# A change to a kernel

A Trainium2 kernel in raw Bass. Each change is traced through the code before it is run; then its result is given, and at the end why.

## The inputs

From the reference program:

~~~python
kernel_name = 'mk_xattn_ffn_d1_seqx_r2_6bf6b0'
~~~

The reference program's inputs, by name, type and shape:

~~~text
x: float32 [32, 512, 512]
ctx_1024: float32 [32, 512, 512]
L0_ffn_W_exp: float32 [512, 2048]
L0_ffn_b_exp: float32 [2048]
L0_ffn_up_weights: float32 [11, 1024, 2, 2]
L0_ffn_up_bias: float32 [2048]
L0_ffn_down_weights: float32 [11, 1024, 2, 2]
L0_ffn_W_con: float32 [2048, 512]
L0_ffn_b_con: float32 [512]
L0_ffn_down_bias: float32 [512]
~~~

## The kernel

This version passes the check below. Parts that the changes do not touch are left out, as marked.

~~~python
import concourse.bass as bass
from concourse import mybir
from contextlib import ExitStack
def xattn_ffn_program(nc, x_in, ctx_in, w_exp, b_exp, up_w, up_bias, down_w, w_con, b_con, down_bias, out):
    f32 = mybir.dt.float32
    f32r = mybir.dt.float32r
    i32 = mybir.dt.int32
    ALU = mybir.AluOpType
    ACT = mybir.ActivationFunctionType
    P = 128
    B, S, D = x_in.shape
    H = w_exp.shape[1]
    KD = D // P
    KH = H // P
    LOW = 7
    HIGH = up_w.shape[0] - LOW
    PAIRS = KH // 2
    E = P // KH
    R = P // E
    G = 4
    Q = 32
    J = 4
# ... lines 23 to 31 left out
    NX = 16
# ... lines 33 to 51 left out
    x_rows, ctx_rows, out_rows = token_rows(x_in), token_rows(ctx_in), token_rows(out)
    w1_dram = nc.dram_tensor("w1_products", (PER, P, 4 * P), f32, kind="Internal").ap()
    up_dram = nc.dram_tensor("up_low_folded", (KH, P, D), f32, kind="Internal").ap()
    w2_dram = nc.dram_tensor("w2_split", (NP, P, 2, 2, D), f32, kind="Internal").ap()
    es = ExitStack()
    with es:
        def sb(name, shape, dt=f32, stack=es):
            return stack.enter_context(nc.sbuf_tensor(name, shape, dt))
        def sem(name):
            return es.enter_context(nc.semaphore(name))
        fold = ExitStack()
        wexp = sb("wexp", [P, KD, H], stack=fold)
        WT = sb("WT", [P, KH, D], stack=fold)
        wcon = sb("wcon", [P, KH, D], stack=fold)
        Z = sb("Z", [P, KH, D], stack=fold)
        HX = sb("HX", [P, 2, R, P], stack=fold)
        LX = sb("LX", [P, 2, KH, P], stack=fold)
        half = sb("half", [P, KH * P // 2], stack=fold)
        sel = sb("sel", [P, HIGH + 2, 2, P], stack=fold)
# ... lines 71 to 80 left out
        sel_parts = sb("sel_parts", [P, 2, 2, P], f32r, stack=over)
        top_sel = sb("top_sel", [P, 4, 2, P], f32r, stack=over)
# ... lines 83 to 103 left out
        xs = [sb("x0", [P, 2 * J, D]), xs1]
        kv = sb("kv", [P, J, D])
# ... lines 106 to 108 left out
        ident = sb("ident", [P, P])
        scr = sb("scr", [P, 8 * P])
        carry = sb("carry", [P, D // Q])
# ... lines 112 to 124 left out
        hc_up = scr[:, 0:HIGH * PAIRS * 4].rearrange("p (s m e) -> p s m e", s=HIGH, m=PAIRS)
        same_e = scr[:, 128:128 + E]
# ... lines 127 to 130 left out
        high_half = scr[:, 640:640 + R * KH // 2]
        high_full = scr[:, 768:768 + R * KH]
# ... lines 133 to 135 left out
        def rank_major(a):
            return a.rearrange("p (e r) -> p r e", e=E)
        def flat(a):
            return a.rearrange("p a b -> p (a b)")
        low_src = [flat(Z[:, 0:8, :]), flat(wcon[:, 8:16, :])]
        low_parts = [csrc_a[:, :], csrc_b[:, :]]
        low_rows = [a.rearrange("k (s n) -> k s n", s=2)
                    for a in (Z[0:KH, 8, 0:4 * P], flat(LX[:, 1, 0:4, :])[0:KH])]
        low_lanes = [flat(a)[0:KH, 0:6 * P].rearrange("k (n m) -> k n m", m=P)
# ... lines 145 to 152 stand in the diff
        ps_ya = ps[4:8]
        end_bank = (ps_yb, ps_a, ps_c, ps_b)
        ps_f = ps[5:8]
        low_loaded = [sem("low_up_loaded"), sem("low_dn_loaded")]
        top_loaded = [sem("top_up_loaded"), sem("top_dn_loaded")]
        coef_loaded = sem("coef_loaded")
# ... lines 159 to 163 left out
        ctx_loaded = [sem("ctxa_loaded"), sem("ctxb_loaded")]
        out_stored = sem("out_stored")
        last_stored = sem("last_stored")
        ident_zero = sem("ident_zero")
        ident_ready = sem("ident_ready")
        sel_zero = sem("sel_zero")
        sel_ready = sem("sel_ready")
        const_ready = sem("const_ready")
# ... lines 172 to 178 stand in the diff
        coef_spread = sem("coef_spread")
        path_product = sem("path_product")
        low_matrix_ready = sem("low_matrix_ready")
        high_matrix_ready = sem("high_matrix_ready")
        yb_step = sem("yb_step")
# ... lines 184 to 187 left out
        fold_made = sem("fold_made")
        fold_kept = {"act": sem("fold_kept_act"), "dve": sem("fold_kept_dve")}
# ... lines 190 to 192 left out
        bias_row_ready = sem("bias_row_ready")
        high_loaded = [sem("high_up_loaded"), sem("high_dn_loaded")]
        HIGH_LOADS = KH - 1
# ... lines 196 to 198 left out
        top_sel_ready = sem("top_sel_ready")
        sel_padded = sem("sel_padded")
# ... lines 201 to 205 left out
        w1_stored = [[sem(f"w1_stored{i}_{g}") for g in range(len(GROUPS))] for i in range(2)]
# ... lines 207 to 275 left out
        kept_count, kept_so_far = [], {"act": 0, "dve": 0}
        for _, _, who in FOLD:
            who = "dve" if who == "split" else who
            kept_so_far[who] += 1
            kept_count.append((who, kept_so_far[who]))
        def wait_kept(eng, kind, i):
            who, count = kept_count[fold_at(kind, i)]
            eng.wait_ge(fold_kept[who], count)
        def fold_at(kind, i):
            return [(a, b) for a, b, _ in FOLD].index((kind, i))
        def src_place(stage):
            n = 4 * KH << stage
            return (P // 2) >> stage, n - 4 * KH, n
        LOW_PLACE = [(0, 448), (0, 384), (0, 256), (0, 0), (1, 0), (2, 0)]
        HIGH_PLACE = [(4, 448), (4, 384), (4, 256), (4, 0)]
        LOWS = LOW - 1
        WHOLE = range(2)
        PARTED = range(LOWS - 2, LOWS)
        PARTS = len(PARTED) + 1
        PLAIN = range(len(WHOLE), PARTED[0])
        def low_part(dn, stage, lane):
            rows, off, n = src_place(stage)
            return low_parts[dn][lane:lane + rows, off:off + n].rearrange("q (b x) -> q b x", b=2)
        def low_whole(dn, stage):
            rows, off, n = src_place(stage)
# ... lines 301 to 308 left out
        UP_DONE = LOWS + HIGH
# ... lines 310 to 402 left out
        def load_lanes(eng, weights, dn):
            eng.dma_start(low_rows[dn], weights[0:len(WHOLE)].rearrange("s (k n) a b -> k s (n a b)", k=KH))\
               .then_inc(low_loaded[dn], NX)
        def load_stages(eng, weights, dn, stages):
            for stage in stages:
                rows, off, n = src_place(stage)
                src = weights[stage].rearrange("(k q l) a b -> q k (l a b)", k=KH, q=rows)
                eng.dma_start(low_src[dn][0:rows, off:off + n].rearrange("q (k n) -> q k n", k=KH), src)\
                  .then_inc(low_loaded[dn], NX)
        LOW_LOADS = 1 + LOWS - len(WHOLE)
# ... lines 413 to 415 left out
        def load_high(eng, weights, dn):
            for b in range(HIGH):
                rows, off, n = src_place(b)
                top = KH >> (b + 1)
                src = weights[LOW + b].rearrange("(i l e n) x y -> i e l (n x y)", i=top, e=E, n=R)
                dst = high_src[dn][0:rows, off:off + n].rearrange("q (l n) -> q l n", l=1 << b)
                for i in range(top):
                    eng.dma_start(dst[i * E:(i + 1) * E], src[i]).then_inc(high_loaded[dn], NX)
        def store_last_row(eng, j, groups):
            end = U - 1
            eng.wait_ge(yb_out, end * (NP * J) + ((NP - 1) * J + j + 1))
            for g in groups:
                eng.dma_start(out_rows[g, end * 2 + 1][:, j, :], xs[end % 2][Q * g:Q * g + Q, J + j, :])\
                  .then_inc(out_stored, NX)
        turned_out = kv[:, :, :].rearrange("p j d -> p (j d)").rearrange("p (c q n) -> p c q n", q=G, n=P)
        def move_xT(eng, h, q, moved):
            for g in range(G):
                eng.dma_start(raw[Q * q:Q * q + Q, h, :, g * P:(g + 1) * P],
                              turned_out[Q * g:Q * g + Q, :, q, :]).then_inc(moved, NX)
        @block.sync
        def _(sp):
            def load_tokens(dst, h, rows, t, loaded):
                for g in range(G):
                    sp.dma_start(dst[Q * g:Q * g + Q, J * h:J * h + J, :], rows[g, t]).then_inc(loaded, NX)
            wexp_src = w_exp.rearrange("(c p) h -> p c h", p=P)
            def load_wexp(q):
# ... lines 442 to 452 stand in the diff
                sp.wait_ge(fold_kept[who], count)
                sp.dma_start(up_dram[k], Z[:, k, :]).then_inc(up_stored, NX)
                if k == 7:
                    load_tokens(raw[:, 1, :, :], 0, ctx_rows, 1, ctx_loaded[1])
                if k == 11:
                    load_top(sp, down_w, 1)
            up_src = up_dram.rearrange("k (e r) d -> (k e) (r d)", e=E)
            sp.wait_ge(up_stored, KH * NX)
            for q in range(len(Z_PARTS) - 1):
                cols = slice(Z_PARTS[q] * D, Z_PARTS[q + 1] * D)
                sp.dma_start(flat(Z[:, :, :])[:, cols], up_src[:, cols]).then_inc(z_loaded[q], NX)
            load_tokens(xs[0], 1, x_rows, 1, x_loaded[1])
            wcon_src = w_con.rearrange("(k e r) d -> (k e) (r d)", e=E, r=R)
            sp.wait_ge(coef_spread, spread_count(1, LOWS - 1))
            for part in range(2):
                cols = slice(part * R * D // 2, (part + 1) * R * D // 2)
                sp.dma_start(flat(wcon[:, :, :])[:, cols], wcon_src[:, cols]).then_inc(wcon_loaded[part], NX)
# ... lines 470 to 485 left out
            def store_w2(i):
                k = W2_ORDER[i]
                who, count = kept_count[fold_at("low_dn", i)]
                sp.wait_ge(fold_kept[who], count)
                to, src = w2_dram[k % NP, :, k // NP], w2_slot(i)
                if W2_USE[i][0] != W2_APART:
                    to, src = to.rearrange("p a d -> p (a d)"), src.rearrange("p a d -> p (a d)")
                sp.dma_start(to, src.bitcast(f32)).then_inc(w2_stored[W2_USE[i][0]], NX)
# ... lines 494 to 520 left out
            def load_x(u, par):
                wait(sp, out_stored, (u - 1) * (2 * G * NX))
                for h in range(2):
                    load_tokens(xs[par], h, x_rows, u * 2 + h, x_loaded[h])
            def body(u, par, first, last):
                go = not last
                for p in range(NP):
# ... lines 528 to 530 left out
                    for m in range(NM):
# ... lines 532 to 538 left out
                        if first and p == 0 and m == 4:
                            sp.wait_ge(fold_made, fold_at("tokens", 2 * J - 1) + 1)
# ... lines 541 to 549 left out
                        if go and p == int(first) and m == (2 if first else NM - 1):
                            sp.wait_ge(xlo_ready, (u + 1) * NM)
                            load_tokens(raw[:, 1, :, :], 0, ctx_rows, u * 2 + 3, ctx_loaded[1])
# ... lines 553 to 559 left out
                        if go and p == 4 and m < G:
# ... lines 561 to 564 left out
                    if go and p == NP - 2:
                        sp.wait_ge(xn_turned, turned_by(2 * u + 3, J))
                        for q in range(G):
# ... lines 568 to 574 left out
                store_last_row(sp, j, (0, 1))
            sp.wait_ge(out_stored, end * (2 * G * NX) + J * G * NX)
            sp.wait_ge(last_stored, G * NX)
        @block.gpsimd
        def _(pool):
            nc.gpsimd.memset(ident[:, :], 0.0).then_inc(ident_zero, 1)
# ... lines 581 to 593 stand in the diff
                    v = sel[0:E * top, b, bit, :].rearrange("q (i t l e) -> q i t l e", t=2, l=1 << b, e=E)[:, :, bit]
                    nc.gpsimd.affine_select(out=v, in_=v, compare_op=ALU.not_equal, fill=1.0, base=0,
                                            pattern=[[-E, top], [0, 1 << b], [-1, E]], channel_multiplier=1)\
# ... lines 597 to 619 stand in the diff
            nc.gpsimd.tensor_tensor(out=bias_row[:, :], in0=bias_row[:, :], in1=bias_tmp, op=ALU.add)\
                .then_inc(bias_row_ready, 1)
            def high_matrix(dn):
                pool.wait_ge(path_product, ALL_DONE if dn else UP_DONE)
                pool.wait_ge(mask_ready, 1)
                if dn:
                    pool.wait_ge(coef_spread, ALL_DONE)
                nc.gpsimd.tensor_tensor(
                    out=HX[:, dn, :, :].rearrange("p r (k e) -> p r k e", e=E),
                    in0=high_full.rearrange("p (r k) -> p r k", r=R).unsqueeze(3).to_broadcast([P, R, KH, E]),
                    in1=same_e.unsqueeze(1).unsqueeze(1).to_broadcast([P, R, KH, E]), op=ALU.mult)\
                    .then_inc(high_matrix_ready, 1)
# ... lines 632 to 637 left out
            def rstd_gated(t, js=range(J)):
                for j in js:
                    pool.wait_ge(mean2_ready, t * J + (j + 1))
                    nc.gpsimd.tensor_tensor(out=ve2[:, j:j + 1], in0=mv2[:, j, 1:2], in1=eps[:, j:j + 1], op=ALU.add)\
                        .then_inc(eps2_added, 1)
                    pool.wait_ge(eps2_added, t * J + (j + 1))
                    nc.gpsimd.tensor_tensor(out=rstd2[:, j:j + 1], in0=ve2[:, j:j + 1], in1=neg_half[:, j:j + 1],
                                            op=ALU.pow).then_inc(rstd2_ready, 1)
# ... lines 646 to 650 left out
            def weight_sums(n):
# ... lines 652 to 655 left out
                s2, s1, s3, s4 = (stmp[:, n % 2, i, :] for i in range(4))
                wait(pool, w1_lo, (n - 1) * NG)
                nc.gpsimd.tensor_tensor(out=s1, in0=a21, in1=a22, op=ALU.add).then_inc(wsum_ready, 1)
                pool.wait_ge(wsum_ready, 4 * n + 1)
                nc.gpsimd.tensor_tensor(out=s2, in0=s1, in1=a11, op=ALU.subtract).then_inc(wsum_ready, 1)
# ... lines 661 to 674 stand in the diff
            weight_sums(0)
            weight_sums(1)
            weight_sums(2)
            weight_sums(3)
            rstd_gated(1, (0,))
            weight_sums(4)
            rstd_gated(1, (1, 2))
            weight_sums(5)
            rstd_gated(1, (3,))
            weight_sums(6)
            weight_sums(7)
            pool.wait_ge(bias_row_ready, 1)
            add_bias(1, 1, xs[0], (0, 1))
            add_bias(1, 1, xs[0], (2, 3))
# ... lines 689 to 695 left out
            for bit in range(HIGH):
                v = yb.rearrange("p (h s l) -> p h s l", s=2, l=1 << bit)
                c = hc_up[:, bit, :, :].rearrange("p (h l) e -> p h l e", l=1 << bit)
                tt = ybt.rearrange("p e (h l) -> p e h l", l=1 << bit)
# ... lines 700 to 710 left out
            add_bias(0, 0, xs[0])
            def body(u, x):
                for h in range(2):
                    rstd_rows(u * 2 + h)
                    rstd_gated(u * 2 + h)
                    add_bias(u * 2 + h, h, x)
            for u in range(1, U):
                body(u, xs[u % 2])
            end = U - 1
            pool.wait_ge(ya_out, U * J)
            for g in range(G):
                pool.dma_start(out_rows[g, end * 2], xs[end % 2][Q * g:Q * g + Q, 0:J, :]).then_inc(last_stored, NX)
        @block.scalar
        def _(act):
# ... lines 725 to 730 stand in the diff
                n = fold_at(kind, i)
                bank = ps_f[n % 3]
                if kind == "low_dn":
                    act.wait_ge(fold_made, n + 1)
                    w2_space_free(act, i)
                    act.activation(w2_slot(i)[:, 0, :], bank[:, :], ACT.Copy).then_inc(hi_split, 1)
                    if i % 2:
                        act.wait_ge(hi_taken, i // 2 + 1)
                        act.activation(w2_slot(i - 1)[:, 1, :], ps_f[(n - 1) % 3][:, :], ACT.Copy)\
                           .then_inc(fold_kept["act"], 1)
                elif FOLD[n][2] == "act":
                    act.wait_ge(fold_made, n + 1)
                    act.activation(*kept(kind, i, bank), ACT.Copy).then_inc(fold_kept["act"], 1)
            def square(u, h):
                act.wait_ge(ctx_loaded[h], (u + 1) * (G * NX))
                act.activation(ctx_rows_of(h), ctx_rows_of(h), ACT.Square).then_inc(squared, 1)
            def coefs_hi(dn, stage):
                act.wait_ge(low_loaded[dn], LOW_LOADS * NX)
                act.wait_ge(parts_zeroed[dn], 1)
                act.activation(low_part(dn, stage, 0), low_whole(dn, stage), ACT.Copy).then_inc(coef_hi, 1)
            def weights_hi(n, groups=range(NG)):
                if n == 0:
                    wait_kept(act, "high_up", R - 1)
                if n == 1:
                    act.wait_ge(top_spread, 2 * TOPS)
                for g in groups:
                    if g == 2:
                        act.wait_ge(wsum_ready, 4 * n + 4)
                    stored, count = w1_store_of(n, g)
                    wait(act, stored, count * NX)
                    act.activation(w1_stage(n, g)[:, :, 0, :], w1_group(n, g), ACT.Copy).then_inc(w1_hi, 1)
            def tokens_hi(u, m, first):
# ... lines 763 to 776 left out
                act.activation(xop[:, XPOS[m], 0, :, :], x_source(m), ACT.Copy).then_inc(xhi_ready, 1)
            def top_hi(dn):
                act.wait_ge(top_loaded[dn], NX)
                act.wait_ge(top_zeroed, dn + 1)
                act.activation(top_part(dn, 0), top_whole(dn), ACT.Copy).then_inc(coef_hi, 1)
            act.wait_ge(ident_ready, 1)
# ... lines 783 to 803 stand in the diff
                fold_step("low_up", k)
                if k in WT_LAST:
# ... lines 806 to 818 stand in the diff
                if r == 6:
                    act.wait_ge(coef_spread, ALL_DONE)
                    act.activation(neg_ident[:, :], ident[:, :], ACT.Copy, scale=-1.0).then_inc(neg_ident_ready, 1)
            for q in range(R // 4):
                fold_step("turn_high", q)
# ... lines 824 to 828 left out
            act.wait_ge(high_matrix_ready, 2)
            act.activation(rank_matrix.rearrange("p (r e) -> p r e", e=E), rank_major(ident[:, :]), ACT.Copy)\
# ... lines 831 to 845 left out
            for r in range(13, R):
# ... lines 847 to 879 left out
            def body(u, par, first, last):
                def copy(p, i, bank, m):
                    act.wait_ge(m_done, u * PER + (p * NM + m + 1))
                    act.activation(st[:, i, :], bank[:, :], ACT.Copy).then_inc(copied, 1)
# ... lines 884 to 893 left out
                def round_g(p, q, n):
# ... lines 895 to 897 left out
                    act.activation(ghi[:, p % 2, q, :], g32[:, q, :], ACT.Copy).then_inc(ghi_ready, 1)
                for p in range(NP):
# ... lines 900 to 914 left out
                    if first and p == 0:
# ... lines 916 to 924 left out
                        act.activation(gelu_bias[:, :], ps_yb[:, 0:KH], ACT.Copy).then_inc(gelu_bias_ready, 1)
# ... lines 926 to 935 left out
                    if first and p == 1:
                        square(u + 1, 0)
# ... lines 938 to 943 left out
                    if p == 0 and not first and not last:
                        square(u + 1, 0)
                    if p == 1 and not first and not last:
                        square(u + 1, 1)
# ... lines 948 to 958 left out
                        round_g(p, 3, 4)
                    if ahead:
                        tokens_hi(u + 1, 5, False)
            supers(act, body)
            for j in range(J):
# ... lines 964 to 970 stand in the diff
            nc.vector.memset(keep[:, :], -1).then_inc(const_base, 1)
            nc.vector.memset(carry[:, :], 0.0).then_inc(carry_saved, 1)
            nc.vector.memset(top_parts[0].bitcast(f32), 0.0).then_inc(top_zeroed, 1)
            def spread_view(a, first, stage, outer):
                order = "p (o a l) -> p o a l"
                if not first and stage in WHOLE:
                    order = "p (l a o) -> p o a l"
                if not first and stage >= PARTED[0]:
                    order = "p (o l a) -> p o a l"
                return a.rearrange(order, o=outer, a=2, l=1 << stage)
            def path_products(dn, first, stages, places, full, spare, outer):
                prev = None
                for stage in range(stages):
# ... lines 984 to 986 left out
                    if stage == PARTED[0] and not dn and not first:
                        top_lo(0)
                    dve.wait_ge(coef_spread, spread_count(dn, first + max(stage, PARTED[0] - 1)))
# ... lines 990 to 992 left out
                    else:
                        dve.wait_ge(path_product, spreads(dn, first + stage - 1))
# ... lines 995 to 1000 left out
                    last.then_inc(path_product, 1)
                    prev = cur
            def lane_rows(dn):
                dve.wait_ge(low_loaded[dn], LOW_LOADS * NX)
                for stage in WHOLE:
                    n = 1 << stage
                    src = low_rows[dn][:, stage, :].rearrange("k (q n b) -> k n q b", n=2 * n, b=2)
                    to = low_lanes[dn][:, 2 * n - 2:4 * n - 2, :].rearrange("k n (q b m) -> k n q b m", b=2, m=n)
                    for m in range(n):
                        nc.vector.tensor_copy(to[:, :, :, :, m], src).then_inc(lanes_ready, 1)
# ... lines 1011 to 1025 left out
            def top_products(dn):
                dve.wait_ge(path_product, spreads(dn, LOWS - 1))
# ... lines 1028 to 1040 left out
            def high_products(dn):
                if dn:
                    dve.wait_ge(high_matrix_ready, 1)
                path_products(dn, LOWS, HIGH, HIGH_PLACE, high_full, high_half, R)
            def fold_step(kind, i):
                n = fold_at(kind, i)
                bank = ps_f[n % 3]
                if kind == "low_dn":
# ... lines 1049 to 1051 left out
                    nc.vector.tensor_tensor(out=w2_slot(i)[:, 1, :], in0=bank[:, :], in1=w2_slot(i)[:, 0, :].bitcast(f32),
                                            op=ALU.subtract).then_inc(fold_kept["dve"], 1)
                elif FOLD[n][2] == "dve":
                    dve.wait_ge(fold_made, n + 1)
                    nc.vector.tensor_copy(*kept(kind, i, bank)).then_inc(fold_kept["dve"], 1)
# ... lines 1057 to 1062 left out
            def scan_chunk(t, h, j):
                n = t * J + j
                rows = ctx_rows_of(h)[:, j, :]
                if j == 0:
                    dve.wait_ge(squared, t + 1)
                if j or t <= 2:
                    wait(dve, gate_turned, n)
                else:
                    dve.wait_ge(xn_turned, turned_by(t, 0))
                nc.vector.transpose(kvT[:, :, :].rearrange("p b i -> p (b i)"), rows).then_inc(kv_turned, 1)
                dve.wait_ge(kv_turned, n + 1)
                dve.wait_ge(carry_saved, n + 1)
                nc.vector.scalar_tensor_tensor(out=kvT[:, :, 0], in0=carry[:, :], scalar=DECAY, in1=kvT[:, :, 0],
                                               op0=ALU.mult, op1=ALU.add).then_inc(carry_added, 1)
                dve.wait_ge(carry_added, n + 1)
                flat = kvT[:, :, :].rearrange("p b i -> p (b i)")
                nc.vector.tensor_tensor_scan(out=flat, data0=decay[:, :], data1=flat, initial=0.0,
                                             op0=ALU.mult, op1=ALU.add).then_inc(scanned, 1)
                dve.wait_ge(scanned, n + 1)
                if j < J - 1:
                    nc.vector.tensor_copy(carry[:, :], kvT[:, :, Q - 1]).then_inc(carry_saved, 1)
                else:
                    nc.vector.tensor_scalar(carry[:, :].bitcast(i32), kvT[:, :, Q - 1].bitcast(i32),
                                            keep[:, bass.ds(t, 1)], None, ALU.bitwise_and).then_inc(carry_saved, 1)
                nc.vector.transpose(rows, flat).then_inc(gate_turned, 1)
# ... lines 1088 to 1092 left out
            def stats1(u, h, x, js, means=True):
                t = u * 2 + h
                if js[0] == 0:
                    dve.wait_ge(x_loaded[h], (u + 1) * (G * NX))
# ... lines 1097 to 1100 left out
            def gate(t, h, x, j):
                n = t * J + j
                c = J * h + j
                rows = ctx_rows_of(h)[:, j, :]
                if j == 0:
                    dve.wait_ge(rstd1_ready, t + 1)
                    dve.wait_ge(gate_turned, t * J + J)
                    dve.wait_ge(mean1_ready, t * J + J)
                nc.vector.scalar_tensor_tensor(out=rows, in0=x[:, c, :], scalar=mv1[:, j, 0:1], in1=rows,
                                               op0=ALU.subtract, op1=ALU.mult).then_inc(gated, 1)
                dve.wait_ge(gated, n + 1)
                nc.vector.scalar_tensor_tensor(out=x[:, c, :], in0=rows, scalar=rstd1[:, j:j + 1],
                                               in1=x[:, c, :], op0=ALU.mult, op1=ALU.add).then_inc(x1_ready, 1)
                dve.wait_ge(x1_ready, n + 1)
                nc.vector.bn_stats(st2[:, j, :], x[:, c, :]).then_inc(stats2_done, 1)
                dve.wait_ge(stats2_done, n + 1)
                nc.vector.memset(wait_pad[:, j:j + 1], 0.0)
                nc.vector.bn_aggr(mv2[:, j, :], st2[:, j, :]).then_inc(mean2_ready, 1)
            def normalise(u, h, x, j):
# ... lines 1120 to 1124 left out
                if u == 0:
# ... lines 1126 to 1128 left out
                    if h:
                        dve.wait_ge(fold_made, fold_at("tokens", j) + 1)
# ... lines 1131 to 1165 left out
            low_products(0)
            top_products(0)
            dve.wait_ge(const_base, 2)
            nc.vector.memset(decay[:, :].rearrange("p (b i) -> p b i", i=Q)[:, :, 0:1], 0.0).then_inc(const_ready, 1)
            nc.vector.memset(keep[:, STEPS_PER_BATCH - 1:T:STEPS_PER_BATCH], 0).then_inc(const_ready, 1)
# ... lines 1171 to 1194 stand in the diff
            for j in range(J):
                normalise(0, 0, xs[0], j)
            scan_chunk(1, 1, 0)
            scan_chunk(1, 1, 1)
            weights_lo(0)
            scan_chunk(1, 1, 2)
            weights_lo(1)
            scan_chunk(1, 1, 3)
            gate(1, 1, xs[0], 0)
            weights_lo(2)
            gate(1, 1, xs[0], 1)
            gate(1, 1, xs[0], 2)
            weights_lo(3)
            gate(1, 1, xs[0], 3)
            weights_lo(4)
            normalise(0, 1, xs[0], 0)
            normalise(0, 1, xs[0], 1)
            weights_lo(5)
            normalise(0, 1, xs[0], 2)
            normalise(0, 1, xs[0], 3)
# ... lines 1215 to 1250 left out
            def body(u, par, first, last):
# ... lines 1252 to 1270 left out
                for p in range(NP):
# ... lines 1272 to 1356 left out
                    if go and p == 2:
                        gate(ta, 0, nxt, 0 if first else 1)
# ... lines 1359 to 1362 left out
                    if go and p == 4:
                        scan_chunk(tb, 1, 2)
                    if go and p == 5:
                        gate(tb, 1, nxt, 2)
# ... lines 1367 to 1373 left out
            x_end = xs[end % 2]
# ... lines 1375 to 1390 left out
            for j in range(J):
                finish_end(j)
            for j in range(J):
                add_b_end(j)
        @block.tensor
# ... lines 1396 to 1408 stand in the diff
                    n = 2 << stage
                    for i in range(n):
                        at = col + i * KH
                        last = nc.tensor.matmul(ps[bank][:, at:at + KH], low_lanes[dn][:, n - 2 + i, :], ident[0:KH, 0:KH],
                                                start=True, stop=True)
                    last.then_inc(coef_spread, 1)
                def parted_spread(place, stage):
                    rows, off, n = src_place(stage)
                    bank = place[0]
                    for c in range(n // 1024):
                        for bit in range(2):
                            at = off + bit * (n // 2) + c * 512
                            last = nc.tensor.matmul(ps[bank + c][:, :], sel_parts[:, stage - PARTED[0], bit, :],
                                                    low_parts[dn][:, at:at + 512],
                                                    start=(bit == 0), stop=(bit == 1))
                    last.then_inc(coef_spread, 1)
                def top(cs):
                    pe.wait_ge(top_sel_ready, 4)
                    pe.wait_ge(coef_lo, dn * PARTS + PARTS)
                    for c in cs:
                        if dn:
                            pe.wait_ge(path_product, spreads(dn, LOWS - 1))
                        elif TOP_FREED[c] is not None:
                            pe.wait_ge(path_product, spreads(dn, TOP_FREED[c]))
                        for bit in range(2):
                            last = nc.tensor.matmul(ps[TOP_PLACE[dn][c]][:, :], top_sel[:, c, bit, :],
                                                    top_parts[dn][:, bit * 512:(bit + 1) * 512],
                                                    start=(bit == 0), stop=(bit == 1))
                        last.then_inc(top_spread, 1)
                def low(stages):
                    pe.wait_ge(low_loaded[dn], LOW_LOADS * NX)
                    for stage in stages:
                        if dn:
                            pe.wait_ge(path_product, max(stage, 3) + 1)
                        if stage in WHOLE:
                            pe.wait_ge(lanes_ready, 3 * dn + 2 * stage + 1)
# ... lines 1445 to 1463 stand in the diff
                bank = ps_f[n % 3]
                if n >= 3:
                    who, count = kept_count[n - 3]
                    pe.wait_ge(fold_kept[who], count)
                if kind == "low_up":
                    nc.tensor.matmul(bank[:, :], LX[:, 0, i, :], WT[:, i, :], start=True, stop=True)\
                        .then_inc(fold_made, 1)
                    return
                if kind == "bcol":
                    pe.wait_ge(bias_rows_loaded, 2 * NX)
                    nc.tensor.transpose(bank[:, 0:2 * KH], bias_rows, ident[0:2 * KH, 0:2 * KH]).then_inc(fold_made, 1)
                    return
                if kind == "bias_low":
# ... lines 1477 to 1479 left out
                    last.then_inc(fold_made, 1)
                    return
                if kind == "low_dn":
                    k = W2_ORDER[i]
                    wait_kept(pe, "back", k)
                    nc.tensor.matmul(bank[:, :], LX[:, 1, k, :], wcon[:, k, :], start=True, stop=True)\
                        .then_inc(fold_made, 1)
                    if i % 2:
                        pe.wait_ge(neg_ident_ready, 1)
                        pe.wait_ge(hi_split, i)
                        nc.tensor.matmul(ps_f[(n - 1) % 3][:, :], neg_ident[:, :], w2_slot(i - 1)[:, 0, :],
# ... lines 1491 to 1494 left out
                for c in range(4):
                    o = bank[:, c * P:(c + 1) * P]
                    block_c = slice(c * P, (c + 1) * P)
                    if kind == "WT":
                        last = nc.tensor.transpose(o, wexp[:, c, i * P:(i + 1) * P], ident[:, :])
                    elif kind == "high_up":
                        last = nc.tensor.matmul(o, Z[:, i, block_c], HX[:, 0, i, :], start=True, stop=True)
                    elif kind == "turn_high":
                        last = nc.tensor.transpose(o, HX[:, 1, 4 * i + c, :], ident[:, :])
                    elif kind == "high_dn":
                        last = nc.tensor.matmul(o, wcon[:, i, block_c], HX[:, 1, i, :], start=True, stop=True)
                    elif kind == "turn_low":
                        last = nc.tensor.transpose(o, LX[:, 1, 4 * i + c, :], ident[:, :])
                    elif kind == "tokens":
                        last = nc.tensor.transpose(o, kv[:, i % J, block_c], ident[:, :])
# ... lines 1510 to 1517 stand in the diff
                    pe.wait_ge(wexp_loaded[k // 4], NX)
                if k == 3:
                    spread_low(PLAIN)
                if k == 5:
                    spread_low(PARTED)
# ... lines 1523 to 1528 left out
                fold_step("WT", k)
            pe.wait_ge(low_matrix_ready, 1)
            for k in range(KH):
                wait_kept(pe, "WT", k)
                fold_step("low_up", k)
                if k in WT_LAST:
                    pe.wait_ge(wexp_loaded[3], NX)
# ... lines 1536 to 1551 stand in the diff
                fold_step("turn_high", q)
            pe.wait_ge(low_matrix_ready, 2)
            for q in range(KH // 4):
                fold_step("turn_low", q)
            for r in range(R):
                if r % (R // 2) == 0:
                    pe.wait_ge(wcon_loaded[r // (R // 2)], NX)
# ... lines 1559 to 1562 left out
                if r == R - 4:
# ... lines 1564 to 1567 left out
            wait_kept(pe, "high_dn", R - 2)
            wait_kept(pe, "high_dn", R - 1)
# ... lines 1570 to 1702 left out
def kernel(**inputs):
# ... lines 1704 to 1713 left out
    shape = inputs['x'].shape
# ... lines 1715 to 1718 left out
~~~

## The check

Each version is built for the chip and then run in the instruction-level simulator with its race detector on. The run must end, and the outputs must be finite and agree with the reference within bounds. A version can fail by a data race, a semaphore race, a deadlock, NaN or inf, wrong values, a read of memory that it has not written, or a refusal by the build. The simulator fills memory that was never written with NaN and refuses most reads of bytes that still belong to an earlier tile.

## Change 1, to the kernel above

~~~diff
--- before.py
+++ after.py
@@ -145,8 +145,8 @@
                      for a in (Z[:, 14:16, :], wcon[:, 0:2, :])]
         top_src = [flat(Z[:, 10:12, :]), flat(WT[:, 8:10, :])]
         top_parts = [parts_up[:, :], csrc_a[:, 8 * P:16 * P]]
-        top_choice = flat(HX[:, 0, 0:8, :]).rearrange("p (o b m) -> p o b m", o=4, b=2)
-        part_choice = flat(HX[:, 0, 8:12, :]).rearrange("p (s b m) -> p s b m", s=2, b=2)
+        dense_high = [flat(HX[:, 0, 0:8, :]), flat(WT[:, 0:2, :])]
+        dense_low = [(Z[:, 15, 2 * P:4 * P], Z[:, 9, :]), (WT[:, 2, 0:2 * P], WT[:, 3, :])]
         high_src = [flat(HX[:, 1, 0:8, :]), flat(HX[:, 1, 8:16, :])]
         ps = [es.enter_context(nc.psum_tensor(f"ps{i}", [P, 512], f32)) for i in range(8)]
         ps_a, ps_b, ps_c, ps_yb = ps[0:4]
@@ -172,7 +172,9 @@
         const_base = sem("const_base")
         neg_ready = sem("neg_ready")
         mask_ready = sem("mask_ready")
-        sel_rounded = sem("sel_rounded")
+        part_sel_ready = sem("part_sel_ready")
+        dense_low_ready = [sem("dense_low_up_ready"), sem("dense_low_dn_ready")]
+        dense_high_ready = [sem("dense_high_up_ready"), sem("dense_high_dn_ready")]
         parts_zeroed = [sem("parts_up_zeroed"), sem("parts_dn_zeroed")]
         coef_hi = sem("coef_hi")
         coef_lo = sem("coef_lo")
@@ -442,11 +444,9 @@
                 part = slice(q * H // 4, (q + 1) * H // 4)
                 sp.dma_start(wexp[:, :, part], wexp_src[:, :, part]).then_inc(wexp_loaded[q], NX)
             load_stages(sp, up_w, 0, reversed(PARTED))
-            for q in range(3):
+            for q in range(4):
                 load_wexp(q)
             load_high(sp, up_w, 0)
-            load_tokens(kv, 0, ctx_rows, 0, ctx_loaded[0])
-            load_wexp(3)
             load_tokens(xs[0], 0, x_rows, 0, x_loaded[0])
             for k in range(KH):
                 who, count = kept_count[fold_at("low_up", k)]
@@ -581,13 +581,20 @@
             pool.wait_ge(ident_zero, 1)
             nc.gpsimd.affine_select(out=ident[:, :], in_=ident[:, :], compare_op=ALU.not_equal, fill=1.0, base=0,
                                     pattern=[[-1, P]], channel_multiplier=1).then_inc(ident_ready, 1)
-            def choose(a, stage):
+            def choose(a, stage, ready):
                 rows = (P // 2) >> stage
                 for bit in range(2):
                     v = a[0:rows, bit, :].rearrange("q (a b) -> q a b", b=1 << stage)
-                    nc.gpsimd.affine_select(out=v, in_=v, compare_op=ALU.not_equal, fill=1.0, base=bit,
+                    nc.gpsimd.affine_select(out=v, in_=v.bitcast(f32), compare_op=ALU.not_equal, fill=1.0, base=bit,
                                             pattern=[[-1, P >> stage], [0, 1 << stage]], channel_multiplier=2)\
-                        .then_inc(sel_ready, 1)
+                        .then_inc(ready, 1)
+            def lay_dense(dst, src, order, ready):
+                half_n = dst.shape[1] // 2
+                v = src.rearrange(order, o=KH, a=2, b=2)
+                for bit in range(2):
+                    to = dst[:, bit * half_n:(bit + 1) * half_n]
+                    nc.gpsimd.tensor_copy(to.rearrange("q (o a l) -> q o a l", o=v.shape[1], a=2), v[:, :, :, :, bit])\
+                        .then_inc(ready, 1)
             def choose_high(b):
                 top = KH >> (b + 1)
                 for bit in range(2):
@@ -597,23 +604,42 @@
                         .then_inc(sel_ready, 1)
             nc.gpsimd.memset(sel_parts[:, :, :, :].bitcast(f32), 0.0).then_inc(sel_padded, 1)
             nc.gpsimd.memset(top_sel[:, :, :, :].bitcast(f32), 0.0).then_inc(sel_padded, 1)
+            pool.wait_ge(sel_padded, 2)
+            for stage in reversed(PARTED):
+                for lane in (0, Q):
+                    choose(sel_parts[lane:lane + Q, stage - PARTED[0]], stage, part_sel_ready)
+            for lane in (0, Q):
+                v = top_sel[lane:lane + Q].rearrange("q o b (h m) -> q o b h m", h=2)
+                for bit in range(2):
+                    nc.gpsimd.affine_select(out=v[:, :, bit, bit, :], in_=v[:, :, bit, bit, :].bitcast(f32),
+                                            compare_op=ALU.not_equal, fill=1.0, base=0,
+                                            pattern=[[-1, 4], [0, P // 2]], channel_multiplier=1)\
+                        .then_inc(top_sel_ready, 1)
+            pool.wait_ge(part_sel_ready, 4 * len(PARTED))
+            pool.wait_ge(top_sel_ready, 4)
             pool.wait_ge(sel_zero, 1)
-            for stage in reversed(PARTED):
-                choose(part_choice[:, stage - PARTED[0]], stage)
-            v = top_choice[0:Q].rearrange("q o b (h m) -> q o b h m", h=2)
-            for bit in range(2):
-                nc.gpsimd.affine_select(out=v[:, :, bit, bit, :], in_=v[:, :, bit, bit, :], compare_op=ALU.not_equal,
-                                        fill=1.0, base=0, pattern=[[-1, 4], [0, P // 2]], channel_multiplier=1)\
-                    .then_inc(top_sel_ready, 1)
-            pool.wait_ge(sel_zero, 2)
             for stage in reversed(PLAIN):
-                choose(sel[:, HIGH + stage - PLAIN[0]], stage)
+                choose(sel[:, HIGH + stage - PLAIN[0]], stage, sel_ready)
+            def dense_lows(dn):
+                pool.wait_ge(low_loaded[dn], LOW_LOADS * NX)
+                for stage in PLAIN:
+                    rows, off, n = src_place(stage)
+                    lay_dense(dense_low[dn][stage - PLAIN[0]][0:rows], low_src[dn][0:rows, off:off + n],
+                              "q (o l a b) -> q o a l b", dense_low_ready[dn])
+            def dense_highs(dn):
+                pool.wait_ge(high_loaded[dn], HIGH_LOADS * NX)
+                for b in range(HIGH):
+                    rows, off, n = src_place(b)
+                    lay_dense(dense_high[dn][0:rows, off:off + n], high_src[dn][0:rows, off:off + n],
+                              "q (l o a b) -> q o a l b", dense_high_ready[dn])
+            dense_lows(0)
             load_lanes(pool, down_w, 1)
             load_stages(pool, down_w, 1, range(len(WHOLE), LOWS))
             nc.gpsimd.memset(parts_zero(1), 0.0).then_inc(parts_zeroed[1], 1)
             for b in range(HIGH):
                 choose_high(b)
             load_high(pool, down_w, 1)
+            dense_highs(0)
             nc.gpsimd.memset(neg_half[:, :], -0.5).then_inc(neg_ready, 1)
             nc.gpsimd.memset(eps[:, :], EPS).then_inc(neg_ready, 1)
             pool.wait_ge(bias_loaded, 2 * NX)
@@ -661,14 +687,15 @@
                 nc.gpsimd.tensor_tensor(out=s3, in0=a11, in1=a21, op=ALU.subtract).then_inc(wsum_ready, 1)
                 pool.wait_ge(wsum_ready, 4 * n + 3)
                 nc.gpsimd.tensor_tensor(out=s4, in0=a12, in1=s2, op=ALU.subtract).then_inc(wsum_ready, 1)
-            high_matrix(0)
+            pool.wait_ge(fold_made, fold_at("low_up", 3) + 1)
+            dense_lows(1)
+            dense_highs(1)
             pool.wait_ge(fold_made, fold_at("low_up", 11) + 1)
             nc.gpsimd.memset(top_parts[1].bitcast(f32), 0.0).then_inc(top_zeroed, 1)
             pool.wait_ge(neg_ready, 2)
             rstd_rows(0)
-            rstd_gated(0, (0, 1))
             high_matrix(1)
-            rstd_gated(0, (2, 3))
+            rstd_gated(0)
             rstd_rows(1)
             wait_kept(pool, "high_up", R - 1)
             pool.wait_ge(low_matrix_ready, 2)
@@ -725,6 +752,8 @@
             load_lanes(act, up_w, 0)
             load_stages(act, up_w, 0, PLAIN)
             load_top(act, up_w, 0)
+            for g in range(G):
+                act.dma_start(kv[Q * g:Q * g + Q, :, :], ctx_rows[g, 0]).then_inc(ctx_loaded[0], NX)
             act.dma_start(bias_rows[0:KH, :], b_exp.rearrange("(k p) -> k p", p=P)).then_inc(bias_rows_loaded, NX)
             act.dma_start(bias_rows[KH:2 * KH, :], up_bias.rearrange("(k p) -> k p", p=P)).then_inc(bias_rows_loaded, NX)
             def fold_step(kind, i):
@@ -783,21 +812,14 @@
             act.activation(scr[:, 1016:1024], ident[:, 0:8], ACT.Gelu)
             act.dma_start(bias_row[:, :], b_con.partition_broadcast(P)).then_inc(bias_loaded, NX)
             act.dma_start(bias_tmp, down_bias.partition_broadcast(P)).then_inc(bias_loaded, NX)
-            act.wait_ge(sel_padded, 2)
-            act.wait_ge(sel_ready, 2 * len(PARTED))
-            for lane in (0, Q):
-                act.activation(sel_parts[lane:lane + Q], part_choice[0:Q], ACT.Copy).then_inc(sel_rounded, 1)
             for stage in PARTED:
                 coefs_hi(0, stage)
             for k in range(3):
                 fold_step("WT", k)
             top_hi(0)
-            act.wait_ge(top_sel_ready, 2)
-            for lane in (0, Q):
-                act.activation(top_sel[lane:lane + Q], top_choice[0:Q], ACT.Copy).then_inc(top_sel_ready, 1)
             for k in range(3, 8):
                 fold_step("WT", k)
-            coefs_hi(1, PARTED[0])
+            square(0, 0)
             for k in range(8, 12):
                 fold_step("WT", k)
             for k in range(KH):
@@ -806,13 +828,17 @@
                     fold_step("WT", WT_LAST[k])
                 if k == BCOL_BEHIND:
                     fold_step("bcol", 0)
-                if k == 1:
-                    coefs_hi(1, PARTED[1])
-                if k == 3:
-                    square(0, 0)
+                if k in (1, 5):
+                    coefs_hi(1, PARTED[k // 5])
             top_hi(1)
             act.dma_start(hc_up, up_w[LOW:LOW + HIGH].rearrange("s (m p) a b -> p s m (a b)", p=P))\
                .then_inc(coef_loaded, NX)
+            act.wait_ge(path_product, UP_DONE)
+            act.wait_ge(mask_ready, 1)
+            for e in range(E):
+                last = act.activation(HX[:, 0, :, :].rearrange("p r (k e) -> p r k e", e=E)[:, :, :, e],
+                                      high_full.rearrange("p (r k) -> p r k", r=R), ACT.Copy, scale=same_e[:, e:e + 1])
+            last.then_inc(high_matrix_ready, 1)
             square(0, 1)
             for r in range(R):
                 fold_step("high_up", r)
@@ -964,7 +990,6 @@
                 store_last_row(act, j, (2, 3))
         @block.vector
         def _(dve):
-            nc.vector.memset(HX[0:Q, 0, 0:12, :], 0.0).then_inc(sel_zero, 1)
             nc.vector.memset(parts_zero(0), 0.0).then_inc(parts_zeroed[0], 1)
             nc.vector.memset(sel[:, :, :, :], 0.0).then_inc(sel_zero, 1)
             nc.vector.memset(decay[:, :], DECAY).then_inc(const_base, 1)
@@ -1171,24 +1196,20 @@
             dve.wait_ge(ident_ready, 1)
             nc.vector.reduce_sum(same_e, ident[:, :].rearrange("p (k e) -> p e k", e=E), axis=mybir.AxisListType.X)\
                 .then_inc(mask_ready, 1)
+            dve.wait_ge(const_ready, 2)
+            dve.wait_ge(bias_row_ready, 1)
+            for j in range(J):
+                scan_chunk(0, 0, j)
             lane_rows(1)
             coefs_lo(1)
-            dve.wait_ge(const_ready, 2)
-            dve.wait_ge(bias_row_ready, 1)
-            scan_chunk(0, 0, 0)
-            scan_chunk(0, 0, 1)
             high_products(0)
-            scan_chunk(0, 0, 2)
             stats1(0, 0, xs[0], range(J))
-            scan_chunk(0, 0, 3)
-            gate(0, 0, xs[0], 0)
-            gate(0, 0, xs[0], 1)
             low_products(1)
             high_products(1)
             top_lo(1)
-            gate(0, 0, xs[0], 2)
-            gate(0, 0, xs[0], 3)
             top_products(1)
+            for j in range(J):
+                gate(0, 0, xs[0], j)
             dve.wait_ge(mean1_ready, J)
             stats1(0, 1, xs[0], range(J), means=False)
             means1(1)
@@ -1396,13 +1417,12 @@
         def _(pe):
             pe.wait_ge(ident_ready, 1)
             def spread(dn):
-                def stage_spread(src, place, stage, choice, order):
-                    rows, off, n = src_place(stage)
+                def stage_spread(dense, place, n, rows, choice):
                     bank, col = place
-                    v = src[0:rows, off:off + n].rearrange(order, o=KH, a=2, b=2)
                     for bit in range(2):
                         last = nc.tensor.matmul(ps[bank][:, col:col + n // 2], sel[0:rows, choice, bit, :],
-                                                v[:, :, :, :, bit], start=(bit == 0), stop=(bit == 1))
+                                                dense[:, bit * (n // 2):(bit + 1) * (n // 2)],
+                                                start=(bit == 0), stop=(bit == 1))
                     last.then_inc(coef_spread, 1)
                 def whole_spread(place, stage):
                     bank, col = place
@@ -1445,19 +1465,23 @@
                             whole_spread(LOW_PLACE[stage], stage)
                         elif stage in PARTED:
                             i = stage - PARTED[0]
-                            pe.wait_ge(sel_rounded, 2)
+                            pe.wait_ge(part_sel_ready, 4 * len(PARTED))
                             pe.wait_ge(coef_lo, dn * PARTS + i + 1)
                             parted_spread(LOW_PLACE[stage], stage)
                         else:
-                            pe.wait_ge(sel_ready, 2 * (LOWS - stage))
-                            stage_spread(low_src[dn], LOW_PLACE[stage], stage, HIGH + stage - PLAIN[0], "q (o l a b) -> q o a l b")
+                            rows, _, n = src_place(stage)
+                            pe.wait_ge(sel_ready, 2 * (PARTED[0] - stage))
+                            pe.wait_ge(dense_low_ready[dn], 2 * (stage - PLAIN[0] + 1))
+                            stage_spread(dense_low[dn][stage - PLAIN[0]][0:rows], LOW_PLACE[stage], n, rows,
+                                         HIGH + stage - PLAIN[0])
                 def high(stages):
-                    pe.wait_ge(high_loaded[dn], HIGH_LOADS * NX)
-                    pe.wait_ge(sel_ready, 2 * (len(PARTED) + len(PLAIN) + HIGH))
+                    pe.wait_ge(dense_high_ready[dn], 2 * HIGH)
+                    pe.wait_ge(sel_ready, 2 * (len(PLAIN) + HIGH))
                     if dn:
                         pe.wait_ge(path_product, UP_DONE)
                     for b in stages:
-                        stage_spread(high_src[dn], HIGH_PLACE[b], b, b, "q (l o a b) -> q o a l b")
+                        rows, off, n = src_place(b)
+                        stage_spread(dense_high[dn][0:rows, off:off + n], HIGH_PLACE[b], n, rows, b)
                 return low, high, top
             def fold_step(kind, i):
                 n = fold_at(kind, i)
@@ -1510,8 +1534,17 @@
                     elif kind == "back":
                         last = nc.tensor.transpose(o, Zd[:, c, i * P:(i + 1) * P], ident[:, :])
                 last.then_inc(fold_made, 1)
+            def keep_clock(kind, i, products):
+                n = fold_at(kind, i)
+                who, count = kept_count[n - 3]
+                pe.wait_ge(fold_kept[who], count)
+                for _ in range(products):
+                    nc.tensor.matmul(ps_f[n % 3][:, :], sel_parts[:, 0, 0, :],
+                                     sel_parts[:, :, :, :].rearrange("p s b m -> p (s b m)"), start=True, stop=True)
             spread_low, spread_high, spread_top = spread(0)
             spread_low_dn, spread_high_dn, spread_top_dn = spread(1)
+            for _ in range(32):
+                nc.tensor.transpose(ps_f[0][:, 0:P], ident[:, :], ident[:, :])
             spread_low(WHOLE)
             for k in range(12):
                 if k % 4 == 0:
@@ -1536,16 +1569,16 @@
                     fold_step("WT", WT_LAST[k])
                 if k == BCOL_BEHIND:
                     fold_step("bcol", 0)
-                if k == 10:
-                    spread_high(range(HIGH))
+            spread_high(range(HIGH))
             spread_low_dn(range(LOWS))
             spread_high_dn(range(HIGH))
+            keep_clock("high_up", 0, 6)
             pe.wait_ge(high_matrix_ready, 1)
             for r in range(R):
                 if r in Z_PARTS:
                     pe.wait_ge(z_loaded[Z_PARTS.index(r)], NX)
                 fold_step("high_up", r)
-                if r == 5:
+                if r == 3:
                     spread_top_dn((0, 1, 2, 3))
             pe.wait_ge(high_matrix_ready, 2)
             for q in range(R // 4):
~~~

### Trace

1. Hunks in order.
 - Views: `top_choice` and `part_choice` go. `dense_high` takes HX[:,0,0:8] and WT[:,0:2]. `dense_low` takes Z[:,15,2P:4P], Z[:,9], WT[:,2,0:2P] and WT[:,3].
 - Semaphores: `sel_rounded` is replaced by `part_sel_ready`, `dense_low_ready` and `dense_high_ready`.
 - SP: four wexp loads in a row; the kv load leaves.
 - Pool: `choose` takes a semaphore; `lay_dense` is new; sel_parts and top_sel are filled directly; dense copies are added; `high_matrix(0)` leaves; `rstd_gated(0)` follows `high_matrix(1)`.
 - Act: kv load, no selector copies, `square(0,0)` and `coefs_hi(1,.)` moved, HX[:,0] built by eight activations.
 - DVE: HX memset gone; scans earlier; gates after `top_products(1)`.
 - PE: dense operands, 32 warm-up transposes, `keep_clock`, `spread_high` after the low_up loop, top spread at r == 3.

2. Sizes. Eight low_lanes rows and the `high_src` views fit KH=16, E=8, R=16, HIGH=4. LOWS=6, PLAIN is 2,3 and PARTED is 4,5. `src_place`: stage 2 is 16 rows, off 192, n 256; stage 3 is 8 rows, off 448, n 512. The dense_low[0] widths are 256 and 512, which match. High b=0: 64 rows, cols 0:64; b=3: 8 rows, cols 448:960; the dense view is 1024 wide.

3. Does `lay_dense` keep the column order? Stage 2: `v` is q,16,2,4,2 with l = 4; `v[..., bit]` is 16x2x4 = 128 columns, written as (o a l). The old moving operand was the same slice in the same order. The high order "q (l o a b)" at b=3 gives l=8, 16*2*8=256, which is half of 512. PE reads `dense[:, bit*(n//2):...]`, the same halves. The copy is SBUF to SBUF with a partition plus three free dims on Pool; it closes.

4. Do the dn=0 dense places collide? low_src[0] is Z 0:8, low_rows[0] is Z row 8, top_src[0] is Z 10:12, and low_lanes[0] is 768 columns from Z 14, ending at Z[:,15,256]. Z[:,15,256:512] and Z[:,9] are untouched by these. low_up results overwrite Z later, after `fold_made` of PE products issued behind `spread_low(PLAIN)` at k == 3. Matmuls complete in program order, as the Trainium skill's TensorE page states, so that is ordered. HX[:,0,0:8] is rewritten by Act only after `act.wait_ge(path_product, UP_DONE)`, which needs the high spreads, which need dense_high_ready. Closed.

5. Do the dn=1 dense places collide? Pool waits `fold_at("low_up", 3) + 1`; PE low_up i reads WT[:,i], so WT 0..3 are read by then. WT_LAST folds write later WT rows, and top_src[1] is WT 8:10. low_src[1] in wcon is reloaded only after coef_spread of dn stage 5, behind PE waits on dense_low_ready[1]. high_src[1] in HX[:,1] is overwritten by Pool's high_matrix(1) after ALL_DONE, behind PE's `dense_high_ready[dn], 2*HIGH`. Any later reuse of WT by a fold result would be behind PE order.

6. Selector counts. part_sel_ready: 2 stages x 2 lanes x 2 bits = 8, wait 4*2 = 8. top_sel_ready: 2 lanes x 2 bits = 4, wait 4. sel_ready: stage 3 gives 2, stage 2 gives 4; the waits are 2*(4-3)=2 and 2*(4-2)=4; with choose_high's 8 the total is 12 = 2*(2+4). dense_low_ready: 2 for stage 2, 4 for stage 3, and dense_high_ready 8 of 8. sel_zero now reaches 1 and Pool waits 1. Pool memsets precede the selects with `sel_padded, 2`, which matters since the Q7 cores are not ordered mutually.

7. Does the select at lane 32 hit the right diagonal? `channel_multiplier=2` at start partition 32 gives 2q + bit only if the channel counts from the operand's start. With absolute numbering the lower lane would be all zero and the low halves of the coefficients would be lost. The Trainium skill does not say how affine_select numbers partitions. This stays a residual risk, not a finding. The output is f32r, read in as f32: both four bytes, values 0 and 1 exact. Slice [32,4,64] matches the pattern [-1,4],[0,64].

8. Act's HX build. out `[:, :, :, e]` is P,R,KH, in is P,R,KH, scale is [P,1] from same_e, waited on by mask_ready. It gives high_full times a per-partition 0/1, equal to the old product. high_full is rewritten by `high_products(1)` after `high_matrix_ready, 1`. Only the last activation increments; Act is strict FIFO per the skill. The second increment is Pool's, after ALL_DONE, so the value 1 can come only from Act.

9. Is there a cycle around `UP_DONE`? Act reaches it after low_up 0..15 and top_hi(1). DVE needs squared >= 1 (Act, after WT 7), then coefs_lo(1) needs Act's coefs_hi at k=1 and k=5, then high_products(0) needs `spread_high` after PE's low_up loop. PE's loop needs keeps; the DVE stream printed here has no fold_step before this point, so it is served by Act. Act's top_hi(1) needs top_loaded[1] (SP, k == 11) and top_zeroed 2 (Pool, after low_up 11). Pool before that needs only loads and low_up 3. Nothing leads back.

10. Pool's later waits: rstd_rows(0) needs stats1, which follows high_products(0) on DVE. high_matrix(1) needs DVE's dn products; high_products(1) needs Act's HX, top_products(1) needs PE at r == 3. The gates follow on DVE, and rstd_gated(0) follows high_matrix(1). No Pool item before high_matrix(1) needs a gate. Closed.

11. With high_matrix(0) gone from Pool, what guards `memset(top_parts[1])` on csrc_a[:,1024:2048]? It overlaps low_parts[0] stage 4 (960:1984) and stage 5 (from 1984). PE read those at k == 5, before low_up 11's fold_made. The memset waits on that, so it is ordered.

12. coef_hi order: two parts dn0, top 0, two parts dn1, top 1, as before. `PARTED[k // 5]` gives 4 at k=1 and 5 at k=5. parts_zeroed[1] comes from Pool before any fold wait.

13. PE extras. Warm-up writes bank 5 after ident_ready, with no reader before WT 0 overwrites it. keep_clock waits the keeper of n-3, the bank's last reader, then PE rewrites it with start=True. Its operands are sel_parts [P,128] and [P,512], fully memset, legal f32r. Could sel_parts' overlay be reused already? weights_hi(0) waits high_up R-1, behind keep_clock on PE; the overlay's other tenants are left out.

14. The kv load on Act: four DMAs of NX to ctx_loaded[0], matching G*NX. Scans run 0..3 before the gates, and const_ready and bias_row_ready are still waited on first. Pool's bias add needs Act's two loads, issued before Act's first coef or fold wait.

15. Weighing: no certain fault is found. The riskiest new access is the dense dn=1 write into WT 0..3, closed by `fold_at("low_up", 3) + 1`. The leftover doubts are partition numbering at lane 32 and hidden tenants of the overlay. The forecast is a pass.

Verdict before the run: it passes the check (chance of passing: 77 in 100).

### Result

The version passed the check.

## Why change 1 passed

A near version failed with a data race:

~~~text
RaceCondition: Serialization hazard (Pool instruction with Q7 core 0 writing SBUF partitions 32-47 then Pool instruction with Q7 core 2 writing SBUF partitions 32-47): the earlier instruction is Pool instruction #21 and engine Pool is only synchronized with Pool instructions through #9 when the current instruction issues; two Q7 cores both reading, or both writing, the same 16 SBUF partitions at the same time can corrupt data and hang the Pool engine (seen on trn2 hardware). Make the Pool engine wait for the earlier instruction's completion before it issues the current one.
Earlier instruction:
[cut]
~~~

From that version to this one:

~~~diff
--- before.py
+++ after.py
@@ -616,4 +616,6 @@
                                             pattern=[[-1, 4], [0, P // 2]], channel_multiplier=1)\
                         .then_inc(top_sel_ready, 1)
+            pool.wait_ge(part_sel_ready, 4 * len(PARTED))
+            pool.wait_ge(top_sel_ready, 4)
             pool.wait_ge(sel_zero, 1)
             for stage in reversed(PLAIN):
~~~

The new selector fills are the fragile place. `for lane in (0, Q)` makes Pool write `sel_parts` and `top_sel` from partition 32, so Q7 core 0 then serves 32-47. A Pool operand starting at 0 and reaching there uses core 2 for the same partitions. `pool.wait_ge(sel_padded, 2)` separates the fills from the full memsets in front of them. `pool.wait_ge(part_sel_ready, 4 * len(PARTED))` and `pool.wait_ge(top_sel_ready, 4)` separate them from what follows: 2 stages x 2 lanes x 2 bits = 8, and 2 lanes x 2 bits = 4.

The near version lacks just those two waits. Its message names core 0 then core 2 writing 32-47, with #21 the earlier. The pair is not named. Likely it is a lane-32 select followed by the `parts_zero(1)` memset (shape not printed) or `choose_high(0)`, 64 rows from 0. The PLAIN selects and their dense copies have only 16 and 8 rows, so core 0 alone. The waits on DVE and DMA semaphores between do not order Pool with itself.

The deciding rule comes from the message; the Trainium skill's GPSIMD page agrees that consecutive Pool instructions are no barrier between cores. Before the change, Pool filled the choices from partition 0 and Act made the lane-32 copies, so this start-32 pairing did not arise.

On a chip. No chip run of this version is shown, and a pass in the simulator leaves that open.

The trace in hindsight. The forecast was right, but the deciding place was missed. Step 6 tied the Q7 hazard only to `sel_padded, 2` and never asked what the two added Pool waits separate from later start-0 writes. Step 2 is false: "Eight low_lanes rows"; the slice is `[0:KH, 0:6 * P]`, 16 rows. Step 9 is false: "needs only loads and low_up 3"; Pool also waits on DVE's `sel_zero`, 1. The cycle check still closes. The pass settles, in the simulator, step 13's doubt on the overlay. Step 5's remark on later WT rows, step 9's keeper claim and step 10's need of `stats1` rest on left-out lines.

To carry over. When Pool work moves to operands starting at a partition other than 0, work out which Q7 core touches each 16-partition group, and check for a Pool wait on completion both before and after, against neighbours with another start.
